# A change to a kernel

A Trainium2 kernel in raw Bass. Each change is traced through the code before it is run; then its result is given, and at the end why.

## The inputs

From the reference program:

~~~python
kernel_name = 'mk_xattn_seq_d2_seqx_r2_f9e0b3'
~~~

The reference program's inputs, by name, type and shape:

~~~text
x: float32 [64, 256, 512]
ctx_512: float32 [64, 256, 256]
L0_xattn_Wq: float32 [512, 512]
L0_xattn_bq: float32 [512]
L0_xattn_Wk: float32 [256, 512]
L0_xattn_bk: float32 [512]
L0_xattn_Wv: float32 [256, 512]
L0_xattn_bv: float32 [512]
L0_xattn_Wo: float32 [512, 512]
L0_xattn_bo: float32 [512]
L1_xattn_Wq: float32 [512, 512]
L1_xattn_bq: float32 [512]
L1_xattn_Wk: float32 [256, 512]
L1_xattn_bk: float32 [512]
L1_xattn_Wv: float32 [256, 512]
L1_xattn_bv: float32 [512]
L1_xattn_gamma: float32 [512]
L1_xattn_beta: float32 [512]
~~~

## The kernel

This version passes the check below. Parts that the changes do not touch are left out, as marked.

~~~python
import concourse.bass as bass
from concourse import mybir
from contextlib import ExitStack
P = 128
NSEQ, S, D, L = 64, 256, 512, 256
H = 512
PAIRS = NSEQ // 2
DT, LT, HT, ST = D // P, L // P, H // P, S // P
# ... lines 9 to 26 stand in the diff
        return (self.last if last else self.body).index(name)
    def number(self, name, i, last=False):
        if i is None:
            return self.index(name, i, last)
# ... lines 31 to 38 stand in the diff
    x_v = x.rearrange("(n s) (p q) d -> n p s (q d)", s=2, q=ST)
    c_v = ctxt.rearrange("(n s) (p q) d -> n p s (q d)", s=2, q=ST)
    o_v = out.rearrange("(n s) (p q) d -> n p s (q d)", s=2, q=ST)
    with ExitStack() as stack:
        def sb(name, shape, dt=f32):
            return stack.enter_context(nc.sbuf_tensor(name, shape, dt))
        def split(name, shape):
            return [sb(name + "_hi", shape, f32r), sb(name + "_lo", shape, f32r)]
        def sem(name):
            return stack.enter_context(nc.semaphore(name))
# ... lines 49 to 62 stand in the diff
        beta_b = sb("beta_b", [P, D])
        bcol = sb("bcol", [P, 3, HT])
        half = sb("half", [P, 2 * ST])
        X = sb("X", [P, 2 * ST, D])
        R = [sb(f"R{n}", [P, 2 * ST, D]) for n in range(2)]
# ... lines 68 to 77 stand in the diff
        yT = split("yT", [P, 2, DT, S])
        E1 = sb("E1", [P, 2 * ST, S])
        w = split("w", [P, 2, ST, S])
        wcT = split("wcT", [P, 2, LT, S])
        srow = sb("srow", [P, 2, S], f32r)
        nmax0, Z0, rz0 = sb("nmax0", [P, 4]), sb("Z0", [P, 4]), sb("rz0", [P, 4])
        nmax1, Z1, rz1 = sb("nmax1", [P, 4]), sb("Z1", [P, 4]), sb("rz1", [P, 4])
        stats = sb("stats", [P, 4, 6])
        msum = sb("msum", [P, 4, 2])
# ... lines 87 to 93 stand in the diff
        su_full = sem("su_full")
        su_act, su_dve = sem("su_act"), sem("su_dve")
# ... lines 96 to 104 stand in the diff
        R_set = sem("R_set")
        mv_set = sem("mv_set")
        norm_set = sem("norm_set")
        Y_set = sem("Y_set")
        Y_mul = sem("Y_mul")
        Y_done = sem("Y_done")
        Cs_hi = sem("Cs_hi")
        norm_step = sem("norm_step")
        rz0_set = sem("rz0_set")
        ln_step = sem("ln_step")
        XS = X[:, :, :].rearrange("p a b -> p (a b)")
        WqN = R[0][:, :, :]
        WqT = R[1][:, :, :]
        WkN = E0[:, :, :].rearrange("p a b -> p (a b)").rearrange("p (t n) -> p t n", t=LT)
        WkT = E1[:, :, :]
# ... lines 120 to 125 stand in the diff
            return ap.bitcast(f32)
        @block.sync
        def _(sp):
            def rows(a):
# ... lines 130 to 134 left out
            sp.wait_ge(su_full, 6)
            sp.dma_start(WqN, rows(Wq1)).then_inc(w_in[4], 16)
            sp.dma_start(WkN, rows(Wk1)).then_inc(w_in[5], 16)
            sp.wait_ge(su_full, 8)
            sp.dma_start(WvN, rows(Wv1)).then_inc(w_in[6], 16)
            sp.wait_ge(su_dve, 13)
            sp.dma_start(C[:, :, :].rearrange("p (s q) l -> p s (q l)", s=2), c_v[0]).then_inc(c_in, 16)
            sp.wait_ge(su_full, 13)
            sp.dma_start(X[:, :, :].rearrange("p (s q) d -> p s (q d)", s=2), x_v[0]).then_inc(x_in, 16)
            def load(n):
                first = isinstance(n, int) and n == 1
# ... lines 146 to 162 left out
        def _(pe):
            def product(dst, stat, mov, k, first=True):
                for t in range(k):
                    for n, (a, b) in enumerate(((0, 0), (0, 1), (1, 0))):
                        last = nc.tensor.matmul(dst, stat(a, t), mov(b, t), start=(first and t == 0 and n == 0),
                                                stop=(t == k - 1 and n == 2))
                return last
# ... lines 170 to 206 left out
            last.then_inc(su_full, 1)
# ... lines 208 to 210 left out
            last.then_inc(su_full, 1)
            pe.wait_ge(su_dve, 10)
            pe.wait_ge(w_in[4], 16)
            for h in range(HT):
                transposes(bank[h], [WqN[:, d, h::HT] for d in range(DT)]).then_inc(su_full, 1)
            pe.wait_ge(w_in[5], 16)
            for h in range(0, HT, 2):
                transposes(bank[4 + h // 2], [WkN[:, l, k::HT] for k in (h, h + 1)
# ... lines 219 to 233 stand in the diff
                k = ring.number(name, i, last)
                if not (isinstance(k, int) and k < 2):
                    pe.wait_ge(free, k - 1)
            def tp(name, i, last, src):
                take(TP, name, i, last, tp_free)
                transposes(tp_bank[TP.bank(name, i, last)], src).then_inc(tp_full, 1)
            def tp_ready(name, i, last):
                pe.wait_ge(tp_free, TP.number(name, i, last) + 1)
            def pj_ready(name, i, last):
                pe.wait_ge(pj_free, PJ.number(name, i, last) + 1)
            def cT_(l, i):
                tp(f"cT{l}", i, False, [C[:, r, l * P:(l + 1) * P] for r in range(4)])
            def xT_(d, i):
                tp(f"xT{d}", i, False, [X[:, r, d * P:(d + 1) * P] for r in range(4)])
            def u_(l, i):
# ... lines 249 to 278 stand in the diff
                for l in range(LT):
                    done = product(pj_bank[PJ.bank(name, i, last)][:, l * S:(l + 1) * S],
                                   lambda a, t: Cs[par][a][:, 2 * s + t, l * P:(l + 1) * P],
                                   lambda b, t: PT[b][:, s, t, :], ST)
                done.then_inc(pj_full, 1)
            def out_(r, i, last):
                s, q = divmod(r, ST)
                if q == 0:
                    pj_ready("P" + "ab"[s], i, last)
# ... lines 288 to 309 stand in the diff
                take(PJ, name, i, last, pj_free)
                for l in range(LT):
                    done = product(pj_bank[PJ.bank(name, i, last)][:, l * S:(l + 1) * S],
                                   lambda a, t: Cs[par][a][:, 2 * s + t, l * P:(l + 1) * P],
                                   lambda b, t: w[b][:, s, t, :], ST)
# ... lines 315 to 320 stand in the diff
                    for b in range(2):
                        done = nc.tensor.matmul(dst, pick[:, :], w[b][:, s, t, :], start=(t == 0 and b == 0),
                                                stop=(t == ST - 1 and b == 1))
                done.then_inc(tp_full, 1)
            def pred_(r, i, last):
                s, q = divmod(r, ST)
                if q == 0:
                    pj_ready("w" + "ab"[s], i, last)
                    tp_ready("s" + "ab"[s], i, last)
                take(OT, f"pred{r}", i, last, ot_free)
                dst = ot_bank[OT.bank(f"pred{r}", i)][:, :]
# ... lines 332 to 340 stand in the diff
            pe.wait_ge(x_in, 16)
            for d in range(DT):
                xT_(d, None)
# ... lines 344 to 397 stand in the diff
                body(2 * j, 0, False)
                body(2 * j + 1, 1, False)
            body(PAIRS - 2, 0, False)
            body(PAIRS - 1, 1, True)
        @block.scalar
        def _(act):
            def copy(dst, src, **kw):
                return nc.scalar.activation(dst, src, ACT.Copy, **kw)
            for n, v in enumerate((bq0, bv0, bk1)):
                act.dma_start(bcol[:, n, :], v.rearrange("(p t) -> p t", p=P)).then_inc(b_in, 16)
# ... lines 408 to 410 left out
            for h in range(HT):
                act.wait_ge(su_full, h + 1)
                copy(WqT[:, h, :], bank[h][:, :]).then_inc(su_act, 1)
            act.wait_ge(su_full, 10)
            for n in range(2):
                copy(A0[0][:, 2 * n:2 * n + 2, :], bank[n][:, :].rearrange("p (a b) -> p a b", a=2),
                     scale=SCALE).then_inc(su_act, 1)
            act.wait_ge(su_full, 12)
            copy(Bv[0][:, 0, :], bank[4][:, :])
            copy(Bv[0][:, 1, :], bank[5][:, :]).then_inc(su_act, 1)
            for h in range(HT):
                act.wait_ge(su_full, 14 + h)
# ... lines 423 to 431 stand in the diff
                copy(dst, tp_bank[TP.bank(name, i, last)][:, cols]).then_inc(tp_hi, 1)
            def pj(name, i, last, dst, bias=None):
                k = PJ.number(name, i, last)
                act.wait_ge(pj_full, k + 1)
                src = pj_bank[PJ.bank(name, i, last)][:, :]
                if bias is None:
# ... lines 438 to 453 stand in the diff
                    r = 2 * s + m
                    done = copy(w[0][:, s, m, :], E1[:, r, :], scale=rz1[:, r:r + 1])
                done.then_inc(w_hi, 1)
            def s_(s, i, last):
                tp("s" + "ab"[s], i, last, srow[:, s, :], slice(0, S))
            def normalise(r, i, par):
                if r == 0:
                    act.wait_ge(norm_set, i + 1)
                    if not (isinstance(i, int) and i == 0):
                        act.wait_ge(y_out, 16 * i)
                nc.scalar.activation(Y[:, r, :], R[par][:, r, :], ACT.Identity, bias=nmr[:, r:r + 1],
                                     scale=rstd[:, r:r + 1]).then_inc(Y_set, 1)
            def context(i, par):
                act.wait_ge(c_in, 16 * i + 16)
# ... lines 468 to 481 stand in the diff
                tp(f"yT{'ab'[s]}{n}", i, last, yT[0][:, s, 2 * n:2 * n + 2, :].rearrange("p a b -> p (a b)"))
            act.wait_ge(b_in, 7 * 16)
            for r in (0, 32):
                copy(bvK[r:r + 1, :], bv1_b[r:r + 1, :])
            copy(w[0][64:65, :, :, :].rearrange("p a b c -> p (a b c)")[:, 0:D], bv1_b[64:65, :]
                 ).then_inc(su_act, 1)
# ... lines 488 to 515 stand in the diff
                yT_(0, 1, i, last)
                if not last:
# ... lines 518 to 544 stand in the diff
                body(2 * j, 0, False)
                body(2 * j + 1, 1, False)
            body(PAIRS - 2, 0, False)
# ... lines 548 to 551 left out
        def _(dve):
# ... lines 553 to 559 left out
            nc.vector.memset(ones_f[:, :], 1.0).then_inc(su_dve, 1)
# ... lines 561 to 565 left out
            dve.wait_ge(su_dve, 1)
# ... lines 567 to 569 left out
            for h in range(0, HT, 2):
                dve.wait_ge(su_full, 7 + h // 2)
                nc.vector.tensor_copy(WvT[:, h:h + 2, :], bank[6 + h // 2][:, :].rearrange(
                    "p (a b) -> p a b", a=2)).then_inc(su_dve, 1)
            for n in range(2):
                dve.wait_ge(su_act, 5 + n)
                nc.vector.scalar_tensor_tensor(
                    A0[1][:, 2 * n:2 * n + 2, :].rearrange("p a b -> p (a b)"), bank[n][:, :], SCALE,
                    fp(A0[0][:, 2 * n:2 * n + 2, :].rearrange("p a b -> p (a b)")),
                    ALU.mult, ALU.subtract).then_inc(su_dve, 1)
            dve.wait_ge(su_full, 11)
            nc.vector.tensor_scalar(c0[:, :], bank[2][:, 0:LT], SCALE, None, ALU.mult).then_inc(su_dve, 1)
            dve.wait_ge(su_act, 7)
# ... lines 583 to 602 stand in the diff
                                    ALU.subtract).then_inc(su_dve, 1)
            dve.wait_ge(su_dve, 17)
            def tp(name, i, last, dst, hi):
                dve.wait_ge(tp_hi, TP.number(name, i, last) + 1)
                minus(dst, tp_bank[TP.bank(name, i, last)][:, :], hi).then_inc(tp_free, 1)
            def pj(name, i, last, dst, hi, bias=None):
                dve.wait_ge(pj_hi, PJ.number(name, i, last) + 1)
                src = pj_bank[PJ.bank(name, i, last)][:, :]
                if bias is None:
                    minus(dst, src, hi).then_inc(pj_free, 1)
# ... lines 613 to 633 stand in the diff
                name = "s" + "ab"[s]
                dve.wait_ge(tp_hi, TP.number(name, i, last) + 1)
                minus(srow[32:33, s, :], tp_bank[TP.bank(name, i, last)][32:33, 0:S], srow[32:33, s, :]
                      ).then_inc(tp_free, 1)
            def yT_(s, n, i, last):
# ... lines 639 to 646 stand in the diff
                    dve.wait_ge(R_set, i + 1)
                    dve.wait_ge(rz0_set, i + 1)
                dve.wait_ge(ot_full, OT.number(f"out{r}", i, last) + 1)
# ... lines 650 to 657 stand in the diff
                for m in range(ST):
                    r = 2 * s + m
                    done = nc.vector.scalar_tensor_tensor(w[1][:, s, m, :], E1[:, r, :], rz1[:, r:r + 1],
                                                          fp(w[0][:, s, m, :]), ALU.mult, ALU.subtract)
                done.then_inc(w_lo, 1)
            def x2(r, i, last, par):
                dve.wait_ge(ot_full, OT.number(f"pred{r}", i, last) + 1)
                nc.vector.tensor_tensor(R[par][:, r, :], ot_bank[OT.bank(f"pred{r}", i)][:, :],
                                        R[par][:, r, :], ALU.add).then_inc(ot_free, 1)
            def statistics(r, i, par):
                if r == 0:
                    dve.wait_ge(ot_free, 8 * i + 8)
                nc.vector.bn_stats(stats[:, r, :], R[par][:, r, :]).then_inc(ln_step, 1)
            def variances(i):
# ... lines 672 to 679 left out
                dve.wait_ge(ln_step, 6 * i + 6)
                if not (isinstance(i, int) and i == 0):
                    dve.wait_ge(norm_set, i)
# ... lines 683 to 750 stand in the diff
                body(2 * j, 0, False)
                body(2 * j + 1, 1, False)
            body(PAIRS - 2, 0, False)
# ... lines 754 to 758 left out
        def _(pool):
# ... lines 760 to 763 left out
            def context(i, par):
                pool.wait_ge(Cs_hi, i + 1)
                nc.gpsimd.tensor_tensor(Cs[par][1][:, :, :], C[:, :, :], fp(Cs[par][0][:, :, :]),
                                        ALU.subtract).then_inc(Cs_set, 1)
            def residual(i, par, first=False):
# ... lines 769 to 771 left out
                for r in range(4):
                    done = nc.gpsimd.tensor_tensor(R[par][:, r, :], X[:, r, :], c1_b[:, :], ALU.add)
# ... lines 774 to 779 left out
            def finish(i):
                for r in range(5):
# ... lines 782 to 785 left out
                    if r > 0:
                        pool.wait_ge(Y_mul, 4 * i + r)
                        done = nc.gpsimd.tensor_tensor(Y[:, r - 1, :], Y[:, r - 1, :], beta_b[:, :], ALU.add)
                done.then_inc(Y_done, 1)
            def body(i, par, first=False):
# ... lines 791 to 826 left out
~~~

## The check

Each version is built for the chip and then run in the instruction-level simulator with its race detector on. The run must end, and the outputs must be finite and agree with the reference within bounds. A version can fail by a data race, a semaphore race, a deadlock, NaN or inf, wrong values, a read of memory that it has not written, or a refusal by the build. The simulator fills memory that was never written with NaN and refuses most reads of bytes that still belong to an earlier tile. The race detector takes semaphore waits and drains, with what follows from them, as order. Queue order serves between TensorE's matmuls and transposes, except in the row-tile case below; on another engine it does not order a compute instruction's write after an earlier compute instruction's read, whatever the distance. It also counts as data races, when nothing orders them, two engines on one PSUM bank and 32-partition quadrant, reads included; two matmuls from different row tiles of one tiling mode into one bank and quadrant; and two Pool instructions in which different Q7 cores both read or both write the same 16 partitions, the cores being counted from each operand's start partition. A wait on an engine's compute instruction covers its earlier compute instructions. Most reads of SBUF or PSUM bytes last written under another tensor's name are refused, padding included.

## Change 1, to the kernel above

~~~diff
--- before.py
+++ after.py
@@ -9,18 +9,16 @@
 W = 2 * S
 SCALE = float(H) ** -0.5
 EPS = 1e-6
-TP_BODY = ["PTa", "PTb", "cT0", "cT1", "xT0", "xT1", "xT2", "xT3", "yTa0", "yTa1", "yTb0", "yTb1",
-           "sa", "sb"]
-PJ_BODY = ["G2", "G3", "Pa", "Pb", "u0", "u1", "wa", "G0", "wb", "G1"]
-SC_BODY = ["S1a", "S1b", "S0a", "S0b"]
+TP_BODY = ["cT0", "cT1", "xT0", "xT1", "xT2", "xT3", "yTa0", "yTa1", "yTb0", "ga", "yTb1", "gb",
+           "sa", "PTa", "sb", "PTb"]
+PJ_BODY = ["Pa", "Pb", "u0", "va", "u1", "vb", "wa", "wb"]
 OT_BODY = ["out0", "out1", "out2", "out3", "pred0", "pred1", "pred2", "pred3"]
-TP_FRONT = ["cT0", "cT1", "xT0", "xT1", "xT2", "xT3"]
-PJ_FRONT = ["u0", "u1", "G0", "G1"]
-SC_FRONT = ["S0a", "S0b"]
+TP_FRONT = ["cT0", "cT1", "xT0", "xT1", "xT2", "xT3", "PTa", "PTb"]
+PJ_FRONT = ["u0", "u1"]
 class Ring:
     def __init__(self, front, body):
         self.front, self.body = front, body
-        self.last = [n for n in body if n not in front or n in ("G2", "G3")]
+        self.last = [n for n in body if n not in front]
     def index(self, name, i, last):
         if i is None:
             return self.front.index(name)
@@ -31,8 +29,9 @@
         return i * len(self.body) + (len(self.front) + self.index(name, i, last))
     def bank(self, name, i, last=False):
         return self.index(name, i, last) % 2
-TP, PJ, SC, OT = (Ring(TP_FRONT, TP_BODY), Ring(PJ_FRONT, PJ_BODY), Ring(SC_FRONT, SC_BODY),
-                  Ring([], OT_BODY))
+TP, PJ, OT = Ring(TP_FRONT, TP_BODY), Ring(PJ_FRONT, PJ_BODY), Ring([], OT_BODY)
+def following(i):
+    return 0 if i is None else i + 1
 def build(nc, x, ctxt, Wq0, bq0, Wk0, Wv0, bv0, Wo0, bo0, Wq1, Wk1, bk1, Wv1, bv1, gamma, beta, out):
     f32, f32r = mybir.dt.float32, mybir.dt.float32r
     ALU, ACT, AX = mybir.AluOpType, mybir.ActivationFunctionType, mybir.AxisListType
@@ -49,14 +48,14 @@
         ident = sb("ident", [P, P])
         A0 = split("A0", [P, DT, L])
         Bv = split("Bv", [P, LT, D])
-        A1T = split("A1T", [P, LT, D])
+        A1 = split("A1", [P, DT, L])
         V1 = split("V1", [P, LT, D])
         pick = sb("pick", [P, P], f32r)
         pick_f = sb("pick_f", [P, P])
         ones_f = sb("ones_f", [P, P])
         bvK = sb("bvK", [P, D], f32r)
         c0 = sb("c0", [P, LT])
-        g1 = sb("g1", [P, DT])
+        g1_b = sb("g1_b", [P, D])
         c1_b = sb("c1_b", [P, D])
         bv1_b = sb("bv1_b", [P, D])
         gamma_b = sb("gamma_b", [P, D])
@@ -68,10 +67,13 @@
         Y = sb("Y", [P, 2 * ST, D])
         C = sb("C", [P, 2 * ST, L])
         Cs = [split(f"C{n}", [P, 2 * ST, L]) for n in range(2)]
-        cT = split("cT", [P, LT, W])
+        cTs = [split(f"cT{n}", [P, LT, W]) for n in range(2)]
         xT = split("xT", [P, DT, W])
         uT = split("uT", [P, LT, W])
-        G = split("G", [P, DT, W])
+        vT = split("vT", [P, 2, LT, S])
+        gx = sb("gx", [P, D])
+        gcol = sb("gcol", [P, 4])
+        gT = sb("gT", [P, 2, S])
         E0 = sb("E0", [P, 2 * ST, S])
         PT = split("PT", [P, 2, ST, S])
         PcT = split("PcT", [P, 2, LT, S])
@@ -87,7 +89,8 @@
         mdif, msq, vin = (sb(n, [P, 4]) for n in ("mdif", "msq", "vin"))
         ve, rstd, nmu, nmr = (sb(n, [P, 4]) for n in ("ve", "rstd", "nmu", "nmr"))
         bank = [stack.enter_context(nc.psum_tensor(f"bank{n}", [P, 512], f32)) for n in range(8)]
-        tp_bank, pj_bank, sc_bank, ot_bank = bank[0:2], bank[2:4], bank[4:6], bank[6:8]
+        tp_bank, pj_bank, ot_bank = bank[0:2], bank[2:4], bank[6:8]
+        S0_bank, S1_bank = bank[4], bank[5]
         w_in = [sem(f"w_in{n}") for n in range(7)]
         b_in = sem("b_in")
         const_set = sem("const_set")
@@ -96,9 +99,11 @@
         x_in, c_in, y_out = sem("x_in"), sem("c_in"), sem("y_out")
         tp_full, tp_hi, tp_free = sem("tp_full"), sem("tp_hi"), sem("tp_free")
         pj_full, pj_hi, pj_free = sem("pj_full"), sem("pj_hi"), sem("pj_free")
-        sc_full, sc_free = sem("sc_full"), sem("sc_free")
         ot_full, ot_free = sem("ot_full"), sem("ot_free")
-        neg_max = sem("neg_max")
+        S0_full, neg_max0, E0_set = sem("S0_full"), sem("neg_max0"), sem("E0_set")
+        S1_full, neg_max1, E1_set = sem("S1_full"), sem("neg_max1"), sem("E1_set")
+        S1_sum = sem("S1_sum")
+        g_set = sem("g_set")
         rz1_set = sem("rz1_set")
         w_hi, w_lo = sem("w_hi"), sem("w_lo")
         Cs_set = sem("Cs_set")
@@ -120,6 +125,7 @@
         WvN = C[:, :, :].rearrange("p a b -> p (a b)").rearrange("p (t n) -> p t n", t=LT)
         WvT = XS[:, 0:HT * L].rearrange("p (t n) -> p t n", t=HT)
         WoN = Y[:, :, :]
+        bkw = Y[:, 0, :].rearrange("p (t n) -> p t n", t=HT)
         bvw = XS[:, HT * L:HT * L + HT * P].rearrange("p (t n) -> p t n", t=HT)
         block = stack.enter_context(nc.Block())
         def fp(ap):
@@ -219,15 +225,16 @@
                                               for l in range(LT)]).then_inc(su_full, 1)
             pe.wait_ge(su_act, 11)
             pe.wait_ge(su_dve, 12)
-            for l in range(LT):
-                for h in range(HT):
-                    last = nc.tensor.matmul(bank[6 + l][:, :], WkT[:, h, l * P:(l + 1) * P], WqT[:, h, :],
-                                            start=(h == 0), stop=(h == HT - 1))
-            last.then_inc(su_full, 1)
-            for d in range(DT):
-                for h in range(HT):
-                    last = nc.tensor.matmul(bank[5][:, d:d + 1], WqT[:, h, d * P:(d + 1) * P],
-                                            bcol[:, 2, h:h + 1], start=(h == 0), stop=(h == HT - 1))
+            for d in range(0, DT, 2):
+                for k in (d, d + 1):
+                    for h in range(HT):
+                        last = nc.tensor.matmul(bank[6 + d // 2][:, (k - d) * L:(k - d + 1) * L],
+                                                WqT[:, h, k * P:(k + 1) * P], WkT[:, h, :],
+                                                start=(h == 0), stop=(h == HT - 1))
+                last.then_inc(su_full, 1)
+            for h in range(HT):
+                last = nc.tensor.matmul(bank[5][:, :], bkw[:, h, :], WqT[:, h, :],
+                                        start=(h == 0), stop=(h == HT - 1))
             last.then_inc(su_full, 1)
             pe.wait_ge(su_dve, 17)
             def take(ring, name, i, last, free):
@@ -249,30 +256,22 @@
                 take(PJ, f"u{l}", i, False, pj_free)
                 product(pj_bank[PJ.bank(f"u{l}", i)][:, :], lambda a, t: A0[a][:, t, l * P:(l + 1) * P],
                         lambda b, t: xT[b][:, t, :], DT).then_inc(pj_full, 1)
-            def G_(d, i, last):
-                take(PJ, f"G{d}", i, last, pj_free)
-                product(pj_bank[PJ.bank(f"G{d}", i, last)][:, :],
-                        lambda a, t: A1T[a][:, t, d * P:(d + 1) * P],
-                        lambda b, t: cT[b][:, t, :], LT).then_inc(pj_full, 1)
-            def S0_(s, i):
-                name = "S0" + "ab"[s]
-                take(SC, name, i, False, sc_free)
+            def S0_(s, i, par):
+                if i is not None or s > 0:
+                    pe.wait_ge(E0_set, 2 * following(i) + s)
                 for q in range(ST):
                     r = s * S + q * P
-                    last = product(sc_bank[SC.bank(name, i)][:, q * S:(q + 1) * S],
+                    last = product(S0_bank[:, q * S:(q + 1) * S],
                                    lambda a, t: uT[a][:, t, r:r + P],
-                                   lambda b, t: cT[b][:, t, s * S:(s + 1) * S], LT)
-                last.then_inc(sc_full, 1)
-            def PT_(s, i, last):
-                name = "PT" + "ab"[s]
-                if isinstance(i, int) and i == 0:
-                    pe.wait_ge(sc_free, SC.number("S0" + "ab"[s], None) + 1)
-                else:
-                    pe.wait_ge(sc_free, SC.number("S0" + "ab"[s], i - 1) + 1)
-                tp(name, i, last, [E0[:, 2 * s + q, k * P:(k + 1) * P] for k in range(ST) for q in range(ST)])
+                                   lambda b, t: cTs[par][b][:, t, s * S:(s + 1) * S], LT)
+                last.then_inc(S0_full, 1)
+            def PT_(s, i):
+                pe.wait_ge(E0_set, 2 * following(i) + (s + 1))
+                tp("PT" + "ab"[s], i, False,
+                   [E0[:, 2 * s + q, k * P:(k + 1) * P] for k in range(ST) for q in range(ST)])
             def Pc_(s, i, last, par):
                 name = "P" + "ab"[s]
-                tp_ready("PT" + "ab"[s], i, last)
+                tp_ready("PT" + "ab"[s], None if isinstance(i, int) and i == 0 else i - 1, False)
                 if s == 0:
                     pe.wait_ge(Cs_set, i + 1)
                 take(PJ, name, i, last, pj_free)
@@ -288,22 +287,32 @@
                 take(OT, f"out{r}", i, last, ot_free)
                 product(ot_bank[OT.bank(f"out{r}", i)][:, :], lambda a, t: PcT[a][:, s, t, q * P:(q + 1) * P],
                         lambda b, t: Bv[b][:, t, :], LT).then_inc(ot_full, 1)
-            def yT_(s, n, i, last):
+            def yT_(s, n, i, last, par):
                 pe.wait_ge(ot_free, OT.number(f"out{2 * s + 1}", i, last) + 1)
-                tp(f"yT{'ab'[s]}{n}", i, last, [R_(i, last)[:, 2 * s + q, d * P:(d + 1) * P]
+                tp(f"yT{'ab'[s]}{n}", i, last, [R[par][:, 2 * s + q, d * P:(d + 1) * P]
                                                 for d in (2 * n, 2 * n + 1) for q in range(ST)])
-            def S1_(s, i, last):
-                name = "S1" + "ab"[s]
+            def g_(s, i, last):
+                pe.wait_ge(g_set, 2 * i + (s + 1))
+                tp("g" + "ab"[s], i, last, [gcol[:, r:r + 1].to_broadcast([P, P]) for r in (2 * s, 2 * s + 1)])
+            def v_(s, i, last):
+                name = "v" + "ab"[s]
                 tp_ready(f"yT{'ab'[s]}1", i, last)
-                take(SC, name, i, last, sc_free)
-                if s == 0:
-                    pj_ready("G3", i, last)
+                take(PJ, name, i, last, pj_free)
+                for l in range(LT):
+                    done = product(pj_bank[PJ.bank(name, i, last)][:, l * S:(l + 1) * S],
+                                   lambda a, t: A1[a][:, t, l * P:(l + 1) * P],
+                                   lambda b, t: yT[b][:, s, t, :], DT)
+                done.then_inc(pj_full, 1)
+            def S1_(s, i, last, par):
+                pj_ready("v" + "ab"[s], i, last)
+                if not (isinstance(i, int) and i == 0 and s == 0):
+                    pe.wait_ge(S1_sum, 2 * i + s)
                 for m in range(ST):
                     c = s * S + m * P
-                    done = product(sc_bank[SC.bank(name, i, last)][:, m * S:(m + 1) * S],
-                                   lambda a, t: G[a][:, t, c:c + P],
-                                   lambda b, t: yT[b][:, s, t, :], DT)
-                done.then_inc(sc_full, 1)
+                    done = product(S1_bank[:, m * S:(m + 1) * S],
+                                   lambda a, t: cTs[par][a][:, t, c:c + P],
+                                   lambda b, t: vT[b][:, s, t, :], LT)
+                done.then_inc(S1_full, 1)
             def wc_(s, i, last, par):
                 name = "w" + "ab"[s]
                 pe.wait_ge(w_lo, 2 * i + (s + 1))
@@ -315,6 +324,7 @@
                 done.then_inc(pj_full, 1)
             def s_(s, i, last):
                 name = "s" + "ab"[s]
+                pe.wait_ge(w_lo, 2 * i + (s + 1))
                 take(TP, name, i, last, tp_free)
                 dst = tp_bank[TP.bank(name, i, last)][:, 0:S]
                 for t in range(ST):
@@ -332,9 +342,6 @@
                 nc.tensor.matmul(dst, srow[:, s, q * P:(q + 1) * P], bvK[:, :], start=True, stop=False)
                 product(dst, lambda a, t: wcT[a][:, s, t, q * P:(q + 1) * P],
                         lambda b, t: V1[b][:, t, :], LT, first=False).then_inc(ot_full, 1)
-            R_now = [None]
-            def R_(i, last):
-                return R_now[0]
             pe.wait_ge(c_in, 16)
             cT_(0, None)
             cT_(1, None)
@@ -344,54 +351,55 @@
             tp_ready("xT3", None, False)
             u_(0, None)
             u_(1, None)
-            G_(0, None, False)
-            G_(1, None, False)
             pj_ready("u1", None, False)
-            S0_(0, None)
-            S0_(1, None)
+            S0_(0, None, 0)
+            S0_(1, None, 0)
+            PT_(0, None)
+            PT_(1, None)
             def body(i, par, last):
-                R_now[0] = R[par]
-                PT_(0, i, last)
-                G_(2, i, last)
-                PT_(1, i, last)
-                G_(3, i, last)
+                Pc_(0, i, last, par)
                 if not last:
                     pe.wait_ge(c_in, 16 * i + 32)
                     cT_(0, i)
-                Pc_(0, i, last, par)
+                Pc_(1, i, last, par)
                 if not last:
                     cT_(1, i)
-                Pc_(1, i, last, par)
-                if not last:
                     pe.wait_ge(x_in, 16 * i + 32)
                 for r in range(4):
+                    out_(r, i, last)
                     if not last:
                         xT_(r, i)
-                    out_(r, i, last)
-                yT_(0, 0, i, last)
-                yT_(0, 1, i, last)
+                yT_(0, 0, i, last, par)
+                yT_(0, 1, i, last, par)
                 if not last:
                     tp_ready("xT3", i, last)
                     u_(0, i)
-                yT_(1, 0, i, last)
-                S1_(0, i, last)
-                yT_(1, 1, i, last)
+                yT_(1, 0, i, last, par)
+                v_(0, i, last)
+                g_(0, i, last)
+                yT_(1, 1, i, last, par)
                 if not last:
                     u_(1, i)
-                S1_(1, i, last)
+                S1_(0, i, last, par)
+                v_(1, i, last)
+                g_(1, i, last)
+                if not last:
+                    pj_ready("u1", i, last)
+                    S0_(0, i, 1 - par)
+                s_(0, i, last)
+                S1_(1, i, last, par)
                 wc_(0, i, last, par)
                 if not last:
-                    pj_ready("u1", i, last)
-                    S0_(0, i)
-                    S0_(1, i)
-                    G_(0, i, last)
-                s_(0, i, last)
+                    S0_(1, i, 1 - par)
+                    PT_(0, i)
+                pred_(0, i, last)
                 wc_(1, i, last, par)
                 s_(1, i, last)
-                if not last:
-                    G_(1, i, last)
-                for r in range(4):
-                    pred_(r, i, last)
+                pred_(1, i, last)
+                if not last:
+                    PT_(1, i)
+                pred_(2, i, last)
+                pred_(3, i, last)
             body(0, 0, False)
             body(1, 1, False)
             with pe.Fori(1, PAIRS // 2 - 1) as j:
@@ -423,9 +431,10 @@
                 copy(WqT[:, h, :], bank[h][:, :]).then_inc(su_act, 1)
             act.wait_ge(w_in[6], 16)
             copy(V1[0][:, :, :], WvN).then_inc(su_act, 1)
-            act.wait_ge(su_full, 20)
-            for l in range(LT):
-                copy(A1T[0][:, l, :], bank[6 + l][:, :], scale=SCALE).then_inc(su_act, 1)
+            for n in range(2):
+                act.wait_ge(su_full, 20 + n)
+                copy(A1[0][:, 2 * n:2 * n + 2, :], bank[6 + n][:, :].rearrange("p (a b) -> p a b", a=2),
+                     scale=SCALE).then_inc(su_act, 1)
             def tp(name, i, last, dst, cols=slice(0, 512)):
                 k = TP.number(name, i, last)
                 act.wait_ge(tp_full, k + 1)
@@ -438,16 +447,20 @@
                     copy(dst, src).then_inc(pj_hi, 1)
                 else:
                     nc.scalar.activation(dst, src, ACT.Identity, bias=bias).then_inc(pj_hi, 1)
-            def exps(layer, s, i, last):
-                name = f"S{layer}" + "ab"[s]
-                E, Z, nmax = (E0, Z0, nmax0) if layer == 0 else (E1, Z1, nmax1)
-                act.wait_ge(neg_max, SC.number(name, i, last) + 1)
+            def exps0(s, i):
+                act.wait_ge(neg_max0, 2 * following(i) + (s + 1))
                 for q in range(ST):
                     r = 2 * s + q
-                    done = nc.scalar.activation(E[:, r, :],
-                                                sc_bank[SC.bank(name, i, last)][:, q * S:(q + 1) * S],
-                                                ACT.Exp, bias=nmax[:, r:r + 1], accum_out=Z[:, r:r + 1])
-                done.then_inc(sc_free, 1)
+                    done = nc.scalar.activation(E0[:, r, :], S0_bank[:, q * S:(q + 1) * S],
+                                                ACT.Exp, bias=nmax0[:, r:r + 1], accum_out=Z0[:, r:r + 1])
+                done.then_inc(E0_set, 1)
+            def exps1(s, i):
+                act.wait_ge(neg_max1, 2 * i + (s + 1))
+                for m in range(ST):
+                    r = 2 * s + m
+                    done = nc.scalar.activation(E1[:, r, :], E1[:, r, :],
+                                                ACT.Exp, bias=nmax1[:, r:r + 1], accum_out=Z1[:, r:r + 1])
+                done.then_inc(E1_set, 1)
             def w_(s, i):
                 act.wait_ge(rz1_set, 2 * i + (s + 1))
                 for m in range(ST):
@@ -468,14 +481,16 @@
                 if not (isinstance(i, int) and i < 2):
                     act.wait_ge(pj_full, PJ.number("wb", i - 2) + 1)
                 copy(Cs[par][0][:, :, :], C[:, :, :]).then_inc(Cs_hi, 1)
-            def cT_(l, i):
-                tp(f"cT{l}", i, False, cT[0][:, l, :])
+            def cT_(l, i, par):
+                tp(f"cT{l}", i, False, cTs[par][0][:, l, :])
             def xT_(d, i):
                 tp(f"xT{d}", i, False, xT[0][:, d, :])
             def u_(l, i):
                 pj(f"u{l}", i, False, uT[0][:, l, :], c0[:, l:l + 1])
-            def G_(d, i, last):
-                pj(f"G{d}", i, last, G[0][:, d, :], g1[:, d:d + 1])
+            def v_(s, i, last):
+                pj("v" + "ab"[s], i, last, flat(vT[0], s))
+            def g_(s, i, last):
+                tp("g" + "ab"[s], i, last, gT[:, s, 0:P], slice(0, P))
             def flat(t, s):
                 return t[:, s, :, :].rearrange("p a b -> p (a b)")
             def yT_(s, n, i, last):
@@ -488,28 +503,23 @@
             context(0, 0)
             act.wait_ge(su_dve, 17)
             for l in range(LT):
-                cT_(l, None)
+                cT_(l, None, 0)
             for d in range(DT):
                 xT_(d, None)
             u_(0, None)
             u_(1, None)
-            G_(0, None, False)
-            G_(1, None, False)
-            exps(0, 0, None, False)
-            exps(0, 1, None, False)
+            exps0(0, None)
+            exps0(1, None)
+            tp("PTa", None, False, flat(PT[0], 0))
+            tp("PTb", None, False, flat(PT[0], 1))
             def body(i, par, last, first=False):
-                tp("PTa", i, last, flat(PT[0], 0))
-                G_(2, i, last)
-                tp("PTb", i, last, flat(PT[0], 1))
-                G_(3, i, last)
-                if not last:
-                    cT_(0, i)
                 pj("Pa", i, last, flat(PcT[0], 0))
                 if not last:
-                    cT_(1, i)
+                    cT_(0, i, 1 - par)
+                pj("Pb", i, last, flat(PcT[0], 1))
+                if not last:
+                    cT_(1, i, 1 - par)
                     context(i + 1, 1 - par)
-                pj("Pb", i, last, flat(PcT[0], 1))
-                if not last:
                     for d in range(DT):
                         xT_(d, i)
                 yT_(0, 0, i, last)
@@ -518,27 +528,33 @@
                     u_(0, i)
                 yT_(1, 0, i, last)
                 if not first:
-                    for r in range(3):
-                        normalise(r, i - 1, 1 - par)
-                exps(1, 0, i, last)
+                    normalise(0, i - 1, 1 - par)
+                    normalise(1, i - 1, 1 - par)
+                v_(0, i, last)
+                g_(0, i, last)
                 yT_(1, 1, i, last)
+                if not first:
+                    normalise(2, i - 1, 1 - par)
+                    normalise(3, i - 1, 1 - par)
+                if not last:
+                    u_(1, i)
+                exps1(0, i)
                 w_(0, i)
-                if not last:
-                    u_(1, i)
-                if not first:
-                    normalise(3, i - 1, 1 - par)
-                exps(1, 1, i, last)
+                v_(1, i, last)
+                g_(1, i, last)
+                if not last:
+                    exps0(0, i)
+                s_(0, i, last)
+                exps1(1, i)
                 pj("wa", i, last, flat(wcT[0], 0))
                 w_(1, i)
                 if not last:
-                    exps(0, 0, i, last)
-                    G_(0, i, last)
-                    exps(0, 1, i, last)
-                s_(0, i, last)
+                    exps0(1, i)
+                    tp("PTa", i, last, flat(PT[0], 0))
                 pj("wb", i, last, flat(wcT[0], 1))
                 s_(1, i, last)
                 if not last:
-                    G_(1, i, last)
+                    tp("PTb", i, last, flat(PT[0], 1))
             body(0, 0, False, True)
             body(1, 1, False)
             with act.Fori(1, PAIRS // 2 - 1) as j:
@@ -583,20 +599,24 @@
             minus(Bv[1][:, 0, :], bank[4][:, :], Bv[0][:, 0, :])
             minus(Bv[1][:, 1, :], bank[5][:, :], Bv[0][:, 1, :]).then_inc(su_dve, 1)
             dve.wait_ge(su_full, 13)
-            nc.vector.tensor_tensor(c1_b[:, :], bank[3][:, :], c1_b[:, :], ALU.add).then_inc(su_dve, 1)
+            nc.vector.tensor_tensor(c1_b[:, :], bank[3][:, :], c1_b[:, :], ALU.add)
+            for h in range(HT):
+                last = nc.vector.tensor_scalar(bkw[:, h, :], ones_f[:, :], bcol[:, 2, h:h + 1], None, ALU.mult)
+            last.then_inc(su_dve, 1)
             for h in range(0, HT, 2):
                 dve.wait_ge(su_full, 18 + h // 2)
                 nc.vector.tensor_copy(WkT[:, h:h + 2, :], bank[4 + h // 2][:, :].rearrange(
                     "p (a b) -> p a b", a=2)).then_inc(su_dve, 1)
             dve.wait_ge(su_act, 12)
             minus(V1[1][:, :, :], WvN, V1[0][:, :, :]).then_inc(su_dve, 1)
-            for l in range(LT):
-                dve.wait_ge(su_act, 13 + l)
-                nc.vector.scalar_tensor_tensor(A1T[1][:, l, :], bank[6 + l][:, :], SCALE,
-                                               fp(A1T[0][:, l, :]), ALU.mult, ALU.subtract
-                                               ).then_inc(su_dve, 1)
-            dve.wait_ge(su_full, 21)
-            nc.vector.tensor_scalar(g1[:, :], bank[5][:, 0:DT], SCALE, None, ALU.mult).then_inc(su_dve, 1)
+            for n in range(2):
+                dve.wait_ge(su_act, 13 + n)
+                nc.vector.scalar_tensor_tensor(
+                    A1[1][:, 2 * n:2 * n + 2, :].rearrange("p a b -> p (a b)"), bank[6 + n][:, :], SCALE,
+                    fp(A1[0][:, 2 * n:2 * n + 2, :].rearrange("p a b -> p (a b)")),
+                    ALU.mult, ALU.subtract).then_inc(su_dve, 1)
+            dve.wait_ge(su_full, 22)
+            nc.vector.tensor_scalar(g1_b[:, :], bank[5][:, :], SCALE, None, ALU.mult).then_inc(su_dve, 1)
             dve.wait_ge(su_act, 15)
             nc.vector.tensor_tensor(bvK[64:65, :], bv1_b[64:65, :],
                                     fp(w[0][64:65, :, :, :].rearrange("p a b c -> p (a b c)")[:, 0:D]),
@@ -613,21 +633,33 @@
                 else:
                     nc.vector.scalar_tensor_tensor(dst, src, bias, fp(hi), ALU.add, ALU.subtract
                                                    ).then_inc(pj_free, 1)
-            def maxima(layer, s, i, last):
-                name = f"S{layer}" + "ab"[s]
-                dve.wait_ge(sc_full, SC.number(name, i, last) + 1)
-                nmax = nmax0 if layer == 0 else nmax1
-                nc.vector.tensor_reduce(nmax[:, 2 * s:2 * s + 2],
-                                        sc_bank[SC.bank(name, i, last)][:, :].rearrange("p (a b) -> p a b", a=ST),
-                                        AX.X, ALU.max, negate=True).then_inc(neg_max, 1)
-            def cT_(l, i):
-                tp(f"cT{l}", i, False, cT[1][:, l, :], cT[0][:, l, :])
+            def negated_maxima(dst, s, src):
+                return nc.vector.tensor_reduce(dst[:, 2 * s:2 * s + 2], src, AX.X, ALU.max, negate=True)
+            def maxima0(s, i):
+                dve.wait_ge(S0_full, 2 * following(i) + (s + 1))
+                negated_maxima(nmax0, s, S0_bank[:, :].rearrange("p (a b) -> p a b", a=ST)
+                               ).then_inc(neg_max0, 1)
+            def maxima1(s, i):
+                dve.wait_ge(S1_full, 2 * i + (s + 1))
+                for m in range(ST):
+                    done = nc.vector.tensor_tensor(E1[:, 2 * s + m, :], S1_bank[:, m * S:(m + 1) * S],
+                                                   gT[:, s, :], ALU.add)
+                done.then_inc(S1_sum, 1)
+                dve.wait_ge(S1_sum, 2 * i + (s + 1))
+                negated_maxima(nmax1, s, E1[:, 2 * s:2 * s + 2, :]).then_inc(neg_max1, 1)
+            def cT_(l, i, par):
+                tp(f"cT{l}", i, False, cTs[par][1][:, l, :], cTs[par][0][:, l, :])
             def xT_(d, i):
                 tp(f"xT{d}", i, False, xT[1][:, d, :], xT[0][:, d, :])
             def u_(l, i):
                 pj(f"u{l}", i, False, uT[1][:, l, :], uT[0][:, l, :], c0[:, l:l + 1])
-            def G_(d, i, last):
-                pj(f"G{d}", i, last, G[1][:, d, :], G[0][:, d, :], g1[:, d:d + 1])
+            def v_(s, i, last):
+                pj("v" + "ab"[s], i, last, flat(vT[1], s), flat(vT[0], s))
+            def g_(s, i, last):
+                name = "g" + "ab"[s]
+                dve.wait_ge(tp_hi, TP.number(name, i, last) + 1)
+                nc.vector.tensor_copy(gT[:, s, P:S], tp_bank[TP.bank(name, i, last)][:, P:S]
+                                      ).then_inc(tp_free, 1)
             def flat(t, s):
                 return t[:, s, :, :].rearrange("p a b -> p (a b)")
             def s_(s, i, last):
@@ -639,8 +671,7 @@
                 tp(f"yT{'ab'[s]}{n}", i, last, *[yT[a][:, s, 2 * n:2 * n + 2, :].rearrange(
                     "p a b -> p (a b)") for a in (1, 0)])
             def P_inv(i):
-                sums = SC.number("S0b", None) if isinstance(i, int) and i == 0 else SC.number("S0b", i - 1)
-                dve.wait_ge(sc_free, sums + 1)
+                dve.wait_ge(E0_set, 2 * i + 2)
                 nc.vector.reciprocal(rz0[:, :], Z0[:, :]).then_inc(rz0_set, 1)
             def x1(r, i, last, par):
                 if r == 0:
@@ -650,8 +681,14 @@
                 nc.vector.scalar_tensor_tensor(R[par][:, r, :], ot_bank[OT.bank(f"out{r}", i)][:, :],
                                                rz0[:, r:r + 1], R[par][:, r, :], ALU.mult, ALU.add
                                                ).then_inc(ot_free, 1)
+            def dot(r, i, last, par):
+                dve.wait_ge(ot_free, OT.number(f"out{r}", i, last) + 1)
+                done = nc.vector.scalar_tensor_tensor(gx[:, :], R[par][:, r, :], 1.0, g1_b[:, :],
+                                                      ALU.mult, ALU.mult, accum_out=gcol[:, r:r + 1])
+                if r % ST == ST - 1:
+                    done.then_inc(g_set, 1)
             def w_inv(s, i, last):
-                dve.wait_ge(sc_free, SC.number("S1" + "ab"[s], i, last) + 1)
+                dve.wait_ge(E1_set, 2 * i + (s + 1))
                 nc.vector.reciprocal(rz1[:, 2 * s:2 * s + 2], Z1[:, 2 * s:2 * s + 2]).then_inc(rz1_set, 1)
             def w_(s, i):
                 dve.wait_ge(w_hi, 2 * i + (s + 1))
@@ -683,68 +720,74 @@
                 nc.vector.tensor_tensor(ve[:, :], vin[:, :], msq[:, :], ALU.add)
                 nc.vector.tensor_scalar(nmu[:, :], msum[:, :, 0], -0.5, None, ALU.mult).then_inc(mv_set, 1)
             for l in range(LT):
-                cT_(l, None)
+                cT_(l, None, 0)
             for d in range(DT):
                 xT_(d, None)
             u_(0, None)
             u_(1, None)
-            G_(0, None, False)
-            G_(1, None, False)
-            maxima(0, 0, None, False)
-            maxima(0, 1, None, False)
+            maxima0(0, None)
+            maxima0(1, None)
+            tp("PTa", None, False, flat(PT[1], 0), flat(PT[0], 0))
+            tp("PTb", None, False, flat(PT[1], 1), flat(PT[0], 1))
             def body(i, par, last, first=False):
-                tp("PTa", i, last, flat(PT[1], 0), flat(PT[0], 0))
-                G_(2, i, last)
-                tp("PTb", i, last, flat(PT[1], 1), flat(PT[0], 1))
                 P_inv(i)
                 if not first:
                     statistics(0, i - 1, 1 - par)
-                G_(3, i, last)
-                if not last:
-                    cT_(0, i)
+                pj("Pa", i, last, flat(PcT[1], 0), flat(PcT[0], 0))
+                if not last:
+                    cT_(0, i, 1 - par)
                 if not first:
                     statistics(1, i - 1, 1 - par)
-                pj("Pa", i, last, flat(PcT[1], 0), flat(PcT[0], 0))
-                if not last:
-                    cT_(1, i)
+                pj("Pb", i, last, flat(PcT[1], 1), flat(PcT[0], 1))
+                if not last:
+                    cT_(1, i, 1 - par)
                 if not first:
                     statistics(2, i - 1, 1 - par)
-                pj("Pb", i, last, flat(PcT[1], 1), flat(PcT[0], 1))
                 for r in range(4):
+                    x1(r, i, last, par)
                     if not last:
                         xT_(r, i)
-                    x1(r, i, last, par)
-                    if r == 1 and not first:
+                    if r == 0 and not first:
                         statistics(3, i - 1, 1 - par)
+                    if r > 0:
+                        dot(r - 1, i, last, par)
                 yT_(0, 0, i, last)
+                dot(3, i, last, par)
                 yT_(0, 1, i, last)
                 if not first:
                     variances(i - 1)
                 if not last:
                     u_(0, i)
                 yT_(1, 0, i, last)
-                maxima(1, 0, i, last)
+                v_(0, i, last)
+                g_(0, i, last)
+                yT_(1, 1, i, last)
+                if not last:
+                    u_(1, i)
+                maxima1(0, i)
                 w_inv(0, i, last)
-                yT_(1, 1, i, last)
                 w_(0, i)
-                if not last:
-                    u_(1, i)
-                maxima(1, 1, i, last)
+                v_(1, i, last)
+                g_(1, i, last)
+                if not last:
+                    maxima0(0, i)
+                s_(0, i, last)
+                maxima1(1, i)
                 w_inv(1, i, last)
                 pj("wa", i, last, flat(wcT[1], 0), flat(wcT[0], 0))
                 if not last:
-                    maxima(0, 0, i, last)
+                    maxima0(1, i)
                 w_(1, i)
                 if not last:
-                    maxima(0, 1, i, last)
-                    G_(0, i, last)
-                s_(0, i, last)
+                    tp("PTa", i, last, flat(PT[1], 0), flat(PT[0], 0))
+                x2(0, i, last, par)
                 pj("wb", i, last, flat(wcT[1], 1), flat(wcT[0], 1))
                 s_(1, i, last)
-                if not last:
-                    G_(1, i, last)
-                for r in range(4):
-                    x2(r, i, last, par)
+                x2(1, i, last, par)
+                if not last:
+                    tp("PTb", i, last, flat(PT[1], 1), flat(PT[0], 1))
+                x2(2, i, last, par)
+                x2(3, i, last, par)
             body(0, 0, False, True)
             body(1, 1, False)
             with dve.Fori(1, PAIRS // 2 - 1) as j:
~~~

### Trace

1. Inventory, in diff order.
- Rings: TP_BODY now has 16 names, PJ_BODY 8, TP_FRONT 8, PJ_FRONT 2; SC is gone.
- `following(i)` is new.
- Buffers: A1 [P,4,256] for A1T; g1_b for g1; cTs doubled; vT, gx, gcol, gT new; G removed.
- PSUM: S0_bank is bank 4, S1_bank is bank 5.
- Semaphores: S0_full, neg_max0, E0_set, S1_full, neg_max1, E1_set, S1_sum, g_set.
- `bkw` is a view of Y row 0.
- PE setup: A1 into banks 6 and 7, g1 into bank 5.
- PE body: new `v_`, `g_`, S0_/S1_ and order.
- ACT: `exps0`, in-place `exps1`, `v_`, `g_`.
- DVE: bkw, `maxima0/1`, `dot`, `g_`, order.

2. Setup counts. Counting back from `dve.wait_ge(su_dve, 17)`: bvK 17, g1_b 16, A1 14-15, V1 13, WkT 11-12, c1/bkw 10. Only the last bkw write increments, so the count holds. su_full: WqT 14-17, WkT 18-19, A1 20 and 21, bank 5 22. ACT waits `20 + n` and DVE waits 22; they agree.

3. Does bkw overwrite WoN too early? DVE waits su_full 13, the product behind c1, which follows the Bv products. PE reads bkw after su_dve 12, which covers 10. ones_f was written before `dve.wait_ge(su_dve, 1)`. The DVE wait for bcol lies in left-out lines. Y is next written by `normalise`, far behind PE's read.

4. Algebra. A1[d,l] = sum_h WqT·WkT. v[l,q] = sum_d A1·y. S1[c,q] = sum_l cT·v. The lost bias g1[d] becomes the dot of R's row with g1_b, one number per query. Transposing `gcol[:, r:r+1].to_broadcast([P, P])` puts query n in column n on every partition, in the q blocks that yT uses. SCALE is in A1 and g1_b. Values agree.

5. Rings. PE TP order: cT0, cT1, xT0-3, yTa0, yTa1, yTb0, ga, yTb1, gb, sa, PTa, sb, PTb; it equals TP_BODY. PJ order: Pa, Pb, u0, va, u1, vb, wa, wb. The last trip drops exactly the front names. For i=0, PTa in the front is number 6 and yTa0 is 8+6=14. ACT and DVE use the same order.

6. S0. Front: S0a no wait, S0b waits E0_set 1, PTa 1, PTb 2. Body i: S0a waits 2i+2, S0b 2i+3, PTa 2i+3, PTb 2i+4; ACT adds two per trip after the front's two. `P_inv(i)` waits 2i+2, met by the front for i=0. Z0 is rewritten only after neg_max0, behind `P_inv` on DVE.

7. S1. S1a waits S1_sum 2i, S1b 2i+1. Bank 5 has DVE as its sole reader, and the first use follows su_dve 17. E1 is now written by DVE; its old reads in DVE `w_` are behind w_lo, awaited by PE in `wc_` before the next S1_full. `exps1` follows neg_max1.

8. Could the engines lock? PE: S1a, vb, gb, S0a, sa (w_lo 2i+1), S1b, wa, S0b, PTa, pred0, wb, sb, pred1, PTb, pred2, pred3. ACT's `w_(0)` and DVE's `w_(0)` need only S1a. ACT `exps0(0)` needs S0a, which precedes sa. DVE `w_inv(1)` precedes its "wa", so ACT's `w_(1)` can go on. pred2 needs x2(0), which DVE does before "wb". No cycle appears.

9. Reuse across trips. cTs[par] is read by S1(i) and overwritten in body i+1 after tp_full of a later transpose. vT, uT, PcT, wcT, PT and srow are each rewritten after a PE product issued behind their last reader. gcol is rewritten after PE's g transposes, seen through tp_hi. `x2` writes R after pred, and PE has waited g_set, so `dot`'s reads are covered.

10. gx. `dot` writes all of `gx[:, :]` four times per trip. On DVE: x1(1), xT1, dot(0), x1(2), xT2, dot(1). dot(1) waits `ot_free` for out1, the increment of x1(1), which stands before dot(0). x1(2) waits ot_full of out2, for which PE needed only x1(0). xT2's `take` covers xT0. Does any wait reach dot(0)? None printed does, and dot(0) carries no increment (r=0). dot(1) and dot(2) are in the same position: dot(2) waits for x1(2), issued before dot(1). These are two writes of one buffer ordered by DVE's queue alone.

11. gT. DVE `g_` writes `gT[:, s, P:S]` with `.then_inc(tp_free, 1)`; `maxima1` reads `gT[:, s, :]`. ACT's half is covered by DVE's tp_hi wait. For DVE's own half, s=0, trip 0: ga is number 17. Between them stand yTb1 (number 18) and u1. PE's take for yTb1 waits tp_free 17, which covers numbers 0..16 (yTb0), not ga. S1a waits va's pj_free, incremented before ga's copy on DVE. gb's take, tp_free 18, would cover ga, but PE issues it after S1a. So S1_full, which maxima1 awaits, says nothing of ga's copy. For s=1, gb is 19; sa's take waits tp_free 19, covering through 18 only, and S1b waits vb and S1_sum 1, both earlier. PE's waits do not cover it either.

12. Does queue order close steps 10 and 11? The Trainium skill, on the Vector engine, says that DRAIN does not make a same-engine read-after-write safe, though one intervening Vector op removed the stale read on silicon. Here at least one op lies between, so values would probably be right. The check, however, counts waits and drains as order and grants queue order explicitly to TensorE alone. The surrounding code follows that: DVE waits `rz0_set` for its own reciprocal several ops back, and `ot_free` for x1 before a distant `dot`. gx and gT have no such wait.

13. Space. G (16 KiB), A1T and g1 leave; A1, vT (8), second cT (8), gx, g1_b and gT (6) arrive, so growth is about 6 KiB per partition. The full total cannot be formed.

14. Weighing. Counts, banks, algebra and progress hold. The weak places are gx written again in trip 0 and, later, gT read by maxima1, both with nothing but the Vector queue between. The doubt is whether the detector accepts distance for write-write and read-after-write. The forecast is a data race, gx first, then gT; otherwise a pass.

Verdict before the run: it fails with a data race (chance of passing: 46 in 100).

### Result

The version was refused by the build.

~~~text
AssertionError: ran out of SBUF while allocating tensor srow (dt.float32r[128, 2, 256]); need 2048B, have 1728B (base=227616, top=229344)
  line 867, in kernel: build(nc, *args)
  line 84, in build: srow = sb("srow", [P, 2, S], f32r)
  line 43, in sb: return stack.enter_context(nc.sbuf_tensor(name, shape, dt))
~~~

## Trying a fix

The build stops at `srow`: it needs 2048 B per partition, while 1728 B lie between base 227616 and top 229344. Step 13 found growth but formed no total. Recounted, `G` (16384), `A1T` (4096) and `g1` (at most 32) leave, where `G` is two halves of 8192. `A1`, `vT` and the second `cT` bring 8192 each, `gx`, `g1_b` and `gT` 2048 each, `gcol` at most 32. Behind `srow` stand thirteen `[P, 4]` tensors, `stats` and `msum`, at most 544 B at 32 B apiece. So 2048 + 544 - 1728 = 864 B must be freed. `gx` takes 2048 B, and nothing reads it: it only receives the products beside `accum_out`. A repair that drops it can use a dead fp32 place of 512 elements. `E1` and `E0` are both idle from the first `x1` to the last `dot`, so dropping `gx` costs no buffer.

~~~diff
--- before.py
+++ after.py
@@ -72,5 +72,4 @@
         uT = split("uT", [P, LT, W])
         vT = split("vT", [P, 2, LT, S])
-        gx = sb("gx", [P, D])
         gcol = sb("gcol", [P, 4])
         gT = sb("gT", [P, 2, S])
@@ -684,5 +683,7 @@
             def dot(r, i, last, par):
                 dve.wait_ge(ot_free, OT.number(f"out{r}", i, last) + 1)
-                done = nc.vector.scalar_tensor_tensor(gx[:, :], R[par][:, r, :], 1.0, g1_b[:, :],
+                s, q = divmod(r, ST)
+                junk = (E1, E0)[q][:, 2 * s:2 * s + 2, :].rearrange("p a b -> p (a b)")
+                done = nc.vector.scalar_tensor_tensor(junk, R[par][:, r, :], 1.0, g1_b[:, :],
                                                       ALU.mult, ALU.mult, accum_out=gcol[:, r:r + 1])
                 if r % ST == ST - 1:
~~~

Base before `srow` falls to 225568, and the tail ends near 228160, below 229344. The four dots get four separate places. `x1` awaits `ot_full`, behind PE's `w_lo` wait and its PT transposes; `maxima1` writes `E1` only after PE waited `g_set`, and `exps0` writes `E0` after `neg_max0`. This also removes step 10's repeated writes. The main risk is step 11: `maxima1` reads DVE's half of `gT` with queue order alone, which the race detector may refuse. Chance of passing: 50 in 100.

The patched version failed with a data race.

~~~text
RaceCondition: Single-core race (core 0)
READ(gT) without proper synchronization with prior op WRITE(gT) which is DVE instruction #70, but this READ is only synchronized with DVE instructions through #69.
Prior Instruction I-3235 : DVE TensorCopy wait:S[tp_hi]>=18 out=[dt.float32@gT_set+128:[[512, 128], [1, 128]]] in=[dt.float32@bank1_set+128:[[512, 128], [1, 128]]]  update:S[tp_free]++1
Current Instruction I-3241 : DVE TensorTensor wait:S[S1_full]>=1 out=[dt.float32@E1_set:[[1024, 128], [1, 256]]] in=[dt.float32@bank5_set:[[512, 128], [1, 256]], dt.float32@gT_set:[[512, 128], [1, 256]]] op=AluOpType.add 
~~~

### A second try, on top of the first

The first try's fault is gone: the allocation fits, and no race on `E0` or `E1` is reported. The fault that it hid now shows, and step 11 found it. DVE instruction #70 is the `tensor_copy` in `g_`: it takes `tp_hi` at 18, which is ga's number 17 plus 1, and writes `gT` from element 128. The current instruction is the add in `maxima1`. It reads all 256 elements of `gT` row 0 behind `S1_full` at 1, which reaches only DVE #69, since PE's S1a needs va's `pj_free`, raised before ga's copy. The change brought in both `g_` and `maxima1` without a wait between them. The copy already raises `tp_free`, so a repair is a wait in `maxima1` for that count. It serves gb alike, where sa's `take` stops one count short, and leaves PE's order alone.

~~~diff
--- before.py
+++ after.py
@@ -639,6 +639,7 @@
                 negated_maxima(nmax0, s, S0_bank[:, :].rearrange("p (a b) -> p a b", a=ST)
                                ).then_inc(neg_max0, 1)
-            def maxima1(s, i):
+            def maxima1(s, i, last):
                 dve.wait_ge(S1_full, 2 * i + (s + 1))
+                dve.wait_ge(tp_free, TP.number("g" + "ab"[s], i, last) + 1)
                 for m in range(ST):
                     done = nc.vector.tensor_tensor(E1[:, 2 * s + m, :], S1_bank[:, m * S:(m + 1) * S],
@@ -766,5 +767,5 @@
                 if not last:
                     u_(1, i)
-                maxima1(0, i)
+                maxima1(0, i, last)
                 w_inv(0, i, last)
                 w_(0, i)
@@ -774,5 +775,5 @@
                     maxima0(0, i)
                 s_(0, i, last)
-                maxima1(1, i)
+                maxima1(1, i, last)
                 w_inv(1, i, last)
                 pj("wa", i, last, flat(wcT[1], 0), flat(wcT[0], 0))
~~~

The wait asks for 18 in trip 0 for ga and 20 for gb, counts that DVE itself raises before each `maxima1`, so it cannot lock, and it covers the copy whatever PE has done. The next trip's writes of `gT` follow PE's `S1_sum` waits. Other reads of DVE's own results have a wait: `rz1` by `w_hi`, `E1` by `S1_sum`, `R` by `ot_free`. What remains is a race through left-out Pool or DMA lines, or a bound on the values. Chance of passing: 77 in 100.

The patched version passed the check.

Both faults are cured for the check: the buffers fit, and the add now waits for the copy. The first try's "`A1T` (4096)" is false: it is two halves of 4096 B, 8192 in all. Its 864 B that "must be freed" is an upper bound; without padding it is 656. PE's `S1_` could wait on `tp_ready` instead. The patched version was not run on a chip.

## Why change 1 failed

The rule is the allocator's: each partition's bytes are summed over all tensors open at the same time, and here the one `ExitStack` keeps all of them open. The Trainium skill's SBUF page gives about 208 KiB usable. The earlier passing kernel's raw sum was 207272 B, so about 5,500 B were left, and that slack protected it. The change grows the sum by 6144 B, to 213416 B without padding.

The second fault has its own rule: on DVE, queue order does not order a read after a write for the race detector. The Trainium skill's Vector page says that the DRAIN does not make a read directly behind the write safe, and that one Vector op between them removed the stale read in its measurements. Here other Vector ops lie between, so the run shows the detector's refusal, not a wrong value on a chip. Before the change the lost bias was `g1`, added as `G` was taken out of PSUM, so no row of it had to be read back.

On a chip. The build refuses this version, so no program exists and nothing reaches a chip.

The trace in hindsight. Step 13 went wrong. It found the growth of about 6 KiB per partition correctly, then closed with "The full total cannot be formed". Every `sb` and `split` call is printed, in the kernel or in the diff's context and added lines, and the sum overflows before any padding. Step 14 then left space out of the ranking. A build refusal comes before any race, so no race could be met first.

The verdict's failure was right, but its kind was not: the build refused the version. Step 11 was borne out once the space was mended, for s=0, and its counts 17, 18 and 19 recount correctly. Step 12's reading of the check, that ops in between give no order, held for that read after a write. Step 10's repeated writes of `gx` were never put to the race detector, because the first patch removed the buffer; whether two writes in DVE's queue alone would be refused stays open.

To carry over. When a change to a raw kernel adds whole SBUF buffers, sum every allocation open at the same time in bytes per partition against the usable size before tracing order. A refused build hides races, so mend those that the trace found as well: for the race detector, a DVE read of DVE's own result needs an explicit drain in between or a wait that reaches the write, either on that result's count or through what another wait implies.
